# A change to a kernel

A Trainium2 kernel in raw Bass for eight cores. Each change is traced through the code before it is run; then its result is given, and at the end why.

## The inputs

From the reference program:

~~~python
kernel_name = 'mk_recurrent_d1_jaxref_2048_2eecd5'
~~~

The reference program's inputs, by name, type and shape, before any split over the cores:

~~~text
L0_attn_x: float32 [8, 2048, 2048]
L0_attn_cache_k: float32 [2, 4096, 4, 1, 128]
L0_attn_cache_v: float32 [2, 4096, 4, 1, 128]
L0_attn_wqkv: float32 [3072, 2048]
L0_attn_wo: float32 [2048, 2048]
L0_attn_norm_w: float32 [2048]
L0_ffn_w_gate: float32 [8192, 2048]
L0_ffn_w_up: float32 [8192, 2048]
L0_ffn_w_down: float32 [2048, 8192]
L0_ffn_ln_weight: float32 [8192]
~~~

## The kernel

This version passes the check below. Parts that the changes do not touch are left out, as marked.

~~~python
from contextlib import ExitStack
import numpy as np
import ml_dtypes
import concourse.bass as bass
import concourse.mybir as mybir
from concourse.bass_utils import run_bass_kernel_spmd
# ... lines 7 to 12 stand in the diff
AX = mybir.AxisListType
NCORES = 8
S = 2048
D = 2048
DQK = 3072
DI = 8192
HD = 128
NH = 16
NKV = 4
NT = S // 128
# ... lines 23 to 28 stand in the diff
PI1 = float(np.float32(TPI))
# ... lines 30 to 35 left out
NEL = float(D * DI)
# ... lines 37 to 39 left out
def qkv_schedule():
    seq = [("A", 0), ("V", 0), ("B", 0), ("C", 0), ("X", 0), ("mm", 0), ("A", 1), ("V", 1), ("tab",),
# ... lines 42 to 48 left out
        for back, what in ((3, "C"), (3, "X"), (2, "B"), (1, "V"), (0, "A")):
# ... lines 50 to 61 left out
def att_schedule(k):
    seq = [("sc", 0)]
# ... lines 64 to 66 left out
    for hh in range(4 * NH):
# ... lines 68 to 70 left out
        if qb > 0:
            seq += [(what, qb - 1, j) for what, j in slots.get(h, [])]
            if h >= 4:
                first = sum(many[:h - 4])
                seq += [("wo", qb - 1, n // 4, n % 4) for n in range(first, first + many[h - 4])]
            for _ in range(2):
                if k < 128:
                    seq.append(("piece", k))
                    k += 1
        seq.append(("pv", hh))
# ... lines 81 to 87 stand in the diff
BATCH = {}
for _item in QKV + ATT:
    if _item[0] in ("X", "ot"):
# ... lines 91 to 95 left out
NBATCH_QKV = sum(k[0] in ("X", "tp") for k in BATCH)
def fills_before(hh):
    qb, h = divmod(hh, NH)
# ... lines 99 to 104 stand in the diff
        self.n = 0
class Chain:
    def __init__(self, eng, own):
        self.eng, self.own, self.last = eng, own, None
    def wait(self):
        if self.last is not None:
            self.eng.wait_ge(self.last.h, self.last.n)
    def done(self, inst, sem=None):
        sem = sem or self.own
        inst.then_inc(sem.h, 1)
        sem.n += 1
        self.last = sem
SEMS = (
    "dve act c_ident c_neg c_norm c_freq c_tpos red sin tab vset "
# ... lines 119 to 140 stand in the diff
        return nc.dram_tensor(name, shape, dt, kind=kind).ap()
    x_d = dram("x", [S, D], F32, "ExternalInput")
    wqkvT_d = dram("wqkvT", [D, DQK], F32, "ExternalInput")
    woT_d = dram("woT", [D, D], F32, "ExternalInput")
    wg_d = dram("wg", [NB, 128, NF * 512], F32, "ExternalInput")
    wu_d = dram("wu", [NB, 128, NF * 512], F32, "ExternalInput")
    wd_d = dram("wd", [NI, 128, D], F32, "ExternalInput")
# ... lines 148 to 158 left out
    xf_d = dram("xf", [NT, 128, D], BF16, "Internal")
    qT_d = dram("qT", [4, 128, 4, S], BF16, "Internal")
    sA_d = dram("sA", [S, D], BF16, "Internal")
    h_d = dram("h", [NT, 128, DI], BF16, "Internal")
    dw_d = dram("dw", [128, NI, D], F8, "Internal")
# ... lines 164 to 181 stand in the diff
        return stat[name][:, i:i + 1]
    arena = nc.alloc_sbuf_tensor("arena", [128, ARENA // 2], BF16)
    places = {}
    def at(name, off, cols, dt):
        key = (name, off, cols)
        if key not in places:
# ... lines 188 to 193 stand in the diff
        return at("v", VT + t * 1032, 516, BF16).rearrange("p (g n) -> p g n", n=129)[:, :, 0:128]
    def v129(c, g):
        return at("v", VT + c * 1032 + g * 258, 129, BF16)
# ... lines 197 to 203 stand in the diff
        return at("xf", XF + t * 4096 + f * 256, 128, BF16)
# ... lines 205 to 208 left out
    def prob(hh, c, c0, n):
# ... lines 210 to 223 stand in the diff
        return banks[i].ap()[:, c0:c0 + n] if i >= 4 else quad.ap()[:, i * 512 + c0:i * 512 + c0 + n]
# ... lines 225 to 230 left out
    GM = [(g, m) for g in range(3) for m in range(6)]
# ... lines 232 to 254 stand in the diff
        def load_piece(k):
            e.dma_start(wp(k), wsrc(k)).then_inc(s[f"pc_in{k % 2}"].h, 16)
        def load_q(k):
# ... lines 258 to 263 stand in the diff
        e.dma_start(freq, bass.AP(freq_d.tensor, 0, [[0, 128], [1, 64]])).then_inc(s["c_freq"].h, 16)
        e.dma_start(tpos, tpos_d).then_inc(s["c_tpos"].h, 16)
        e.dma_start(neg, neg_d).then_inc(s["c_neg"].h, 16)
# ... lines 267 to 269 left out
        for item in QKV:
# ... lines 271 to 273 left out
            elif item[0] == "X":
                t = item[1]
                e.wait_ge(s["tev"].h, BATCH[item + (1,)] + 1)
                e.dma_start(xf_d[t], at("xft", XF + t * 4096, 2048, BF16)).then_inc(s["xf_st"].h, 16)
            elif item[0] == "tp":
                t, m = UNITS[item[1]]
                ts = GROUPS[GROUP_OF[t]]
                if m < 4 and t == ts[-1]:
# ... lines 282 to 284 left out
                    e.dma_start(qT_d[m][:, :, ts[0] * 128:ts[0] * 128 + n], src).then_inc(
# ... lines 286 to 293 left out
        e.wait_ge(s["mm"].h, len(UNITS))
# ... lines 295 to 297 left out
        for item in ATT:
# ... lines 299 to 302 left out
            elif item[0] == "piece":
                e.wait_ge(s["pc"].h, item[1] + 1)
# ... lines 305 to 312 stand in the diff
                e.wait_ge(s["woe"].h, wo_n + 1)
                e.dma_start(sA_d[t * 128:(t + 1) * 128, o * 512:(o + 1) * 512],
                            at("sas", SAS + (wo_n % 4) * 1024, 512, BF16)).then_inc(s[f"sa_st{wo_n % 4}"].h, 16)
                wo_n += 1
# ... lines 317 to 364 stand in the diff
            e.dma_start(at("hr", HR, DI, BF16), h_d[t]).then_inc(s["hr_in"].h, 16)
            if t > 0:
                finish(e, s, t - 1)
        finish(e, s, NT - 1)
# ... lines 369 to 377 stand in the diff
            i = k % 2
            if k >= 2:
                e.wait_ge(s["osum"].h, k - 1)
                e.dma_start(out_d[((k - 2) // 4) * 128:((k - 2) // 4 + 1) * 128, ((k - 2) % 4) * 512:((k - 2) % 4 + 1) * 512],
                            at("xr", XR + i * 2048, 512, F32)).then_inc(s[f"out_st{i}"].h, 16)
# ... lines 383 to 387 left out
            if k == NT * 4 - 1:
                for z in (k - 1, k):
                    e.wait_ge(s["osum"].h, z + 1)
                    e.dma_start(out_d[t * 128:(t + 1) * 128, (z % 4) * 512:(z % 4 + 1) * 512],
                                at("xr", XR + (z % 2) * 2048, 512, F32)).then_inc(s[f"out_st{z % 2}"].h, 16)
# ... lines 393 to 403 left out
        done = 0
# ... lines 405 to 426 left out
        for nb in range(NB):
# ... lines 428 to 431 left out
    def tensor_program(e, s):
# ... lines 433 to 443 left out
        for item in QKV:
# ... lines 445 to 476 left out
        for item in ATT:
# ... lines 478 to 519 left out
            elif item[0] == "wo":
# ... lines 521 to 526 left out
                else:
                    e.wait_ge(s["woe"].h, max(wo_n - 3, 48))
                    e.wait_ge(s["ex"].h, fills_before(64))
                    dst = wo_n % 4
                e.wait_ge(s["tev"].h, BATCH[("ot", qb, j, 1)] + 1)
                e.wait_ge(s[f"wo_in{k % 2}"].h, (k // 2 + 1) * 32)
                for f in range(NF):
                    mm = e.matmul(bank(dst), at("qof", QOF + j * 4096 + f * 256, 128, BF16),
                                  at("wo", WO + (k % 2) * 16384 + f * 1024, 512, BF16),
                                  start=(f == 0), stop=(f == NF - 1))
                mm.then_inc(s["wom"].h, 1)
                wo_n += 1
                if wo_n == 48:
                    e.wait_ge(s["wsum"].h, 1)
# ... lines 541 to 576 stand in the diff
            if n >= 2:
                e.wait_ge(s["htev"].h, n - 1)
            for i in range(8):
                mm = e.transpose(banks[6 + n % 2].ap().bitcast(BF16)[:, i * 128:(i + 1) * 128],
                                 at("hb", HB + ((b // 2) % 2) * 4096 + ((b % 2) * 8 + i) * 256, 128, BF16), ident)
            mm.then_inc(s["htm"].h, 1)
        for b in range(8):
            turn(0, b)
        for t in range(NT):
            e.wait_ge(s["htev"].h, 8 * (t + 1))
            for half in range(2):
# ... lines 588 to 603 stand in the diff
            c.wait()
            c.done(v.tensor_tensor(tmp, r, r, ALU.mult))
# ... lines 606 to 611 left out
        def tables():
# ... lines 613 to 615 left out
            ki = at("ki", TMP + 4096, 1024, I16)
            r = [at("ared", TMP + 6144 + i * 4096, 1024, F32) for i in range(2)]
            c.wait()
            c.done(v.tensor_tensor(ang.rearrange("p (t n) -> p t n", n=64),
                                   bass.AP(tpos.tensor, 0, [tpos.ap[0], [1, NT], [0, 64]]),
                                   bass.AP(freq.tensor, 0, [freq.ap[0], [0, NT], [1, 64]]), ALU.mult))
            for half in range(2):
                if half == 1:
                    c.wait()
                    c.done(v.tensor_scalar(ang, ang, HPI1, HPI2, ALU.add, ALU.add))
# ... lines 626 to 642 left out
            c.done(v.tensor_scalar_mul(ct, ct, st("c_ax", t)))
            c.done(v.tensor_scalar_mul(stb, stb, st("c_ax", t)))
# ... lines 645 to 650 left out
        for item in QKV:
# ... lines 652 to 656 left out
                c.done(v.tensor_reduce(st("c_min", t), xt(t), axis=AX.X, op=ALU.min))
# ... lines 658 to 661 left out
                c.done(v.tensor_single_scalar(m, st("c_sum", t), 1.0 / D, ALU.mult))
# ... lines 663 to 665 left out
                c.done(v.scalar_tensor_tensor(st("c_t2", t), st("c_ssq", t), 1.0 / D, t1, ALU.mult, ALU.subtract),
                       s["var"])
# ... lines 668 to 676 left out
                c.done(v.scalar_tensor_tensor(t1, st("c_min", t), -1.0, m, ALU.mult, ALU.add))
                c.wait()
                c.done(v.scalar_tensor_tensor(t2, st("c_max", t), m, t1, ALU.subtract, ALU.max))
# ... lines 680 to 684 left out
                c.done(v.tensor_scalar(st("c_sp", t), t2, 127.0, r, ALU.mult, ALU.mult))
                c.wait()
                c.done(v.tensor_scalar(st("c_bp", t), m, st("c_sp", t), -1.0, ALU.mult, ALU.mult), s["spb"])
# ... lines 688 to 701 left out
            elif what == "rope":
# ... lines 703 to 710 left out
                v.wait_ge(s["mm"].h, i + 1)
# ... lines 712 to 723 left out
            elif what == "tp":
# ... lines 725 to 728 left out
                src = tbank(BATCH[item])[:, 0:512].rearrange("p (h n) -> p h n", n=128)
                if m == 4:
                    dst = at("kTall", KT, NKV * S, BF16).rearrange("p (h n) -> p h n", n=S)[:, :, t * 128:(t + 1) * 128]
                else:
# ... lines 733 to 735 left out
                    dst = at("qs", QS + (stores % 2) * 6144, 4 * n, BF16).rearrange("p (h n) -> p h n", n=n)[
# ... lines 737 to 742 stand in the diff
        for item in ATT:
            what = item[0]
            if what == "pv":
                hh = item[1]
                qb, h = divmod(hh, NH)
                for jp in range(2):
# ... lines 749 to 753 left out
                    dst = ob(qb, 2 * jp, 4096).rearrange("p (j n) -> p j n", n=2048)[:, :, h * 128:(h + 1) * 128]
# ... lines 755 to 765 left out
                c.done(v.tensor_scalar(st("o_t2", n), st("o_ssq", n), 1.0 / D, 1e-5, ALU.mult, ALU.add), s["ovar"])
# ... lines 767 to 776 left out
                c.done(v.tensor_scalar(t1, st("o_sp", n), r, 1e-5, ALU.mult, ALU.max))
                c.wait()
                c.done(v.tensor_single_scalar(st("o_ax", n), t1, INV127, ALU.mult))
                c.done(v.reciprocal(t2, t1))
                c.wait()
                c.done(v.tensor_scalar(st("o_sp", n), t2, 127.0, r, ALU.mult, ALU.mult))
# ... lines 783 to 788 left out
            elif what == "ot":
                _, qb, j = item
                if qb > 0 and j == 0:
# ... lines 792 to 797 stand in the diff
# ... lines 798 to 802 left out
                if wo_n == 48:
# ... lines 804 to 809 left out
                    c.done(v.reciprocal(wsc[:, 2:4], wsc[:, 0:2]), s["wsc"])
# ... lines 811 to 869 stand in the diff
        c.done(v.reduce_max(stat["h_mx"], hmx.rearrange("p (t n) -> p t n", n=NB), axis=AX.X))
        c.wait()
        c.done(v.tensor_scalar(t2, stat["h_ss"], 1.0 / DI, 1e-6, ALU.mult, ALU.add), s["hvar"])
        v.wait_ge(s["hrr"].h, 1)
        small_rsqrt(r, t2, t1)
        c.wait()
        c.done(v.tensor_tensor(t1, stat["h_mx"], r, ALU.mult))
# ... lines 877 to 881 left out
        c.done(v.scalar_tensor_tensor(stat["h_sp"], t2, 127.0, r, ALU.mult, ALU.mult))
        c.wait()
        c.done(v.tensor_scalar(stat["h_ad"], t1, INV127, wsc[:, 4:5], ALU.mult, ALU.mult), s["hsp"])
        def turned(t, b):
            n = t * 8 + b
            v.wait_ge(s["htm"].h, n + 1)
            if b == 0 and t >= 2:
                v.wait_ge(s["dm"].h, 2 * (t - 1))
            c.done(v.tensor_copy(at("hfb", HF + (t % 2) * 16384 + b * 2048, 1024, BF16),
                                 banks[6 + n % 2].ap().bitcast(BF16)), s["htev"])
        def quantize(t, q):
            n = t * 4 + q
            if q == 0:
                v.wait_ge(s["hr_in"].h, (t + 1) * 16)
            c.wait()
            c.done(v.tensor_scalar_mul(at("hi", HI, 2048, I16), at("hrq", HR + q * 4096, 2048, BF16), st("h_sp", t)))
            if n >= 2:
                v.wait_ge(s["htm"].h, (n - 1) * 2)
            c.wait()
            c.done(v.tensor_copy(at("hbq", HB + (n % 2) * 4096, 2048, BF16), at("hi", HI, 2048, I16)), s["hb"])
        def combine(t, n):
# ... lines 903 to 905 left out
            v.wait_ge(s["gsil"].h, k + 1)
            v.wait_ge(s[f"sa_in{i}"].h, (k // 2 + 1) * 16)
            c.done(v.tensor_tensor(go, go, sa, ALU.mult))
# ... lines 909 to 915 stand in the diff
# ... lines 916 to 932 left out
    def scalar_program(a, s):
        c = Chain(a, s["act"])
# ... lines 935 to 940 stand in the diff
# ... lines 941 to 953 left out
            elif what == "tab":
                for half in range(2):
                    a.wait_ge(s["red"].h, half + 1)
# ... lines 957 to 980 left out
        a.wait_ge(s["mm"].h, len(UNITS))
# ... lines 982 to 984 left out
        for item in ATT:
            what = item[0]
            if what == "sc":
# ... lines 988 to 991 left out
                for fill in range(2 * qb + 2):
# ... lines 993 to 997 left out
                    else:
                        for half in range(2):
                            cc = (fill - 2 * qb) * 2 + half
                            w = 512 - cc * 128
                            c.done(a.activation(prob(hh, 4 * qb + cc, cc * 128, w),
                                                bank((n % 2) * 2 + half, cc * 128, w), ACT.Exp, scale=SCALE),
# ... lines 1004 to 1009 stand in the diff
                a.wait_ge(s["pve"].h, 32 * (qb + 1))
                c.wait()
                c.done(a.activation(at("sq", SQ, D, BF16), ob(qb, j), ACT.Square, accum_out=st("o_ssq", n)), s["osq"])
                a.wait_ge(s["ovar"].h, n + 1)
# ... lines 1014 to 1065 stand in the diff
        c.done(a.activation(stat["h_r"], stat["h_r"], ACT.Exp, scale=-0.5), s["hrr"])
        a.wait_ge(s["hsp"].h, 1)
        for t in range(NT):
            for n in range(4):
                k = t * 4 + n
                a.wait_ge(s["dm"].h, 2 * t + n // 2 + 1)
# ... lines 1072 to 1090 left out
        base = h * HD
# ... lines 1092 to 1114 left out
~~~

## The check

Each version is built for the chip and then run in the instruction-level simulator with its race detector on. The run must end, and the outputs must be finite and agree with the reference within bounds. A version can fail by a data race, a semaphore race, a deadlock, NaN or inf, wrong values, a read of memory that it has not written, or a refusal by the build. The simulator fills memory that was never written with NaN and refuses most reads of bytes that still belong to an earlier tile. The race detector takes semaphore waits and drains, with what follows from them, as order. Queue order serves between TensorE's matmuls and transposes, except in the row-tile case below; on another engine it does not order a compute instruction's write after an earlier compute instruction's read, whatever the distance. It also counts as data races, when nothing orders them, two engines on one PSUM bank and 32-partition quadrant, reads included; two matmuls from different row tiles of one tiling mode into one bank and quadrant; and two Pool instructions in which different Q7 cores both read or both write the same 16 partitions, the cores being counted from each operand's start partition. A wait on an engine's compute instruction covers its earlier compute instructions. Most reads of SBUF or PSUM bytes last written under another tensor's name are refused, padding included.

## Change 1, to the kernel above

~~~diff
--- before.py
+++ after.py
@@ -7,6 +7,7 @@
 F32 = mybir.dt.float32
 BF16 = mybir.dt.bfloat16
 I16 = mybir.dt.int16
+F16 = mybir.dt.float16
 F8 = mybir.dt.float8e4
 ALU = mybir.AluOpType
 ACT = mybir.ActivationFunctionType
@@ -23,6 +24,7 @@
 NF = D // 128
 NI = DI // 128
 NB = DI // 512
+NQD = NB * 8
 INV127 = float(np.float32(1.0) / np.float32(127.0))
 SCALE = float(np.float32(1.0) / np.sqrt(np.float64(HD)).astype(np.float32))
 TPI = 2 * np.pi
@@ -81,7 +83,9 @@
     seq += [("piece", i) for i in range(k, 128)]
     seq += [("onA", 3, 0), ("onA", 3, 1), ("onB", 3, 0), ("ot", 3, 0), ("onA", 3, 2), ("onB", 3, 1), ("ot", 3, 1),
             ("onA", 3, 3), ("onB", 3, 2), ("ot", 3, 2), ("onB", 3, 3), ("ot", 3, 3)]
-    seq += [("wo", 3, n // 4, n % 4) for n in range(16)]
+    for n in range(16):
+        seq += [("wo", 3, n // 4, n % 4), ("first", n)]
+    seq += [("sums", p) for p in range(4)]
     return seq
 QKV, NPQ = qkv_schedule()
 ATT = att_schedule(NPQ)
@@ -99,6 +103,27 @@
     return sum(NH * (2 * b + 2) for b in range(qb)) + h * (2 * qb + 2)
 def unit_evictions(i):
     return sum(UNITS[n][1] < 5 for n in range(i + 1)), sum(UNITS[n][1] == 5 for n in range(i + 1))
+MADE = {}
+for _q in range(NQD + 1):
+    _names = [("P1", _q), ("P2", _q)] if _q < NQD else []
+    _names += [("P4", _q - 1), ("P3", _q - 1)] if _q > 0 else []
+    _names += [("P6", _q), ("P5", _q), ("P7", _q)] if _q < NQD else []
+    for _n in _names:
+        MADE[_n] = len(MADE) + 1
+def quad_pieces(q):
+    nb, p = divmod(q, 8)
+    out = [("w", nb + 1, i // 4, i % 4) for i in (2 * p, 2 * p + 1)] if nb + 1 < NB else []
+    if q < 56:
+        out += [("s", i) for i in range(q * 128 // 56, (q + 1) * 128 // 56)]
+    elif 57 <= q < 120:
+        out += [("d", i) for i in range((q - 57) * 128 // 63, (q - 56) * 128 // 63)]
+    return out
+FIRST = [("w", 0, i // 4, i % 4) for i in range(16)]
+PIECES = FIRST + [p for q in range(NQD) for p in quad_pieces(q)]
+PNO = {p: n for n, p in enumerate(PIECES)}
+CNO = {p: n for n, p in enumerate(p for p in PIECES if p[0] != "s")}
+def pieces_done(n):
+    return sum(p[0] != "s" for p in PIECES[:n]), sum(p[0] == "s" for p in PIECES[:n])
 class Sem:
     def __init__(self, handle):
         self.h = handle
@@ -119,22 +144,24 @@
     "x_in0 x_in1 xs var rr spb xi xb tmm tev xf_st wq_in0 wq_in1 mm evq evv rot qs_st0 qs_st1 "
     "pc_in0 pc_in1 pc qh_in0 qh_in1 qh_in2 scm ex pvm pve osq ovar orr oxi oq wo_in0 wo_in1 wom woe "
     "sa_st0 sa_st1 sa_st2 sa_st3 wsum wtm wsc "
-    "xf_in fp_in0 fp_in1 fp_in2 fp_in3 ci tern gm um silu hprod hsq hln h_st0 h_st1 h_st2 h_st3 lnw_in0 lnw_in1 "
-    "dsum dtm dwsc d8 d8_st0 d8_st1 "
-    "hvar hrr hsp dw_in0 dw_in1 dw_in2 dw_in3 dw_in4 dw_in5 dw_in6 dw_in7 hr_in hb htm htev dm gsil "
+    "xa_in0 xa_in1 xa_in2 xa_in3 xa_in4 xa_in5 xa_in6 xa_in7 asum fp_in0 fp_in1 fp_in2 fp_in3 ci tern t1 t2 t3 t4 "
+    "prod cp1 cp2 cp3 si0 si1 g0 u1 u0 hprod hsq hln h_st0 h_st1 h_st2 lnw_in0 lnw_in1 "
+    "dsum dtot dtm dwsc d8 d8_st0 d8_st1 "
+    "hvar hrr hsp dw_in0 dw_in1 dw_in2 dw_in3 dw_in4 dw_in5 dw_in6 dw_in7 dw_in8 hr_in hb htm htev dm gsil "
     "xr_in0 xr_in1 sa_in0 sa_in1 osum out_st0 out_st1"
 ).split()
 KT, VT, WP = 0, 16384, 32896
 XF, WQ, XT, XI, XB, QS, RT, RQ, CT, ST = 49280, 114816, 147584, 163968, 168064, 172160, 184448, 188544, 191616, 195712
 TMP = 131200
-PR, QH, OB, QOF, WO, OI, QO, SQ, SAS, NRM = 49280, 82048, 94336, 127104, 143488, 176256, 180352, 184448, 188544, 192640
-X2 = [t * 4096 for t in range(8)] + [49280 + t * 4096 for t in range(8)]
-TW = [82048, 98432, 114816, 131200]
-FP = [WP, WP + 8192, 147584, 155776]
-D8, CI, SG, HS, LNW, HSQ = 163968, 196736, 188544, 190592, 194688, 168064
-DW = [82048, 98432, 0, 16384, 49280, 65664, 114816, 131200]
-HF, HR, HI, HB, XR, SA, GO = 147584, WP, 180352, 184448, 192640, 196736, 198784
-ARENA = 204928
+PR, QH, OB, QOF, WO, OI, QO, SQ, SAS, NRM = 49280, 82048, 94336, 127104, 143488, 176256, 180352, 184448, 188544, 200704
+XA = [49280 + p * 14336 for p in range(3)] + [94336 + p * 14336 for p in range(5)]
+WB = [0, 166016]
+FP = [WP, WP + 4096, WP + 8192, WP + 12288]
+HS, SG0, D8, CI, SB, LNW, SG1 = 28672, 31744, 92288, 194688, 198784, 204928, 206976
+DWO = [f * 2048 for f in range(14)] + [XA[i // 7] + (i % 7) * 2048 for i in range(50)]
+HF, HR, HI, HB, XR, SA, GO = 153728, WP, 194688, 186496, 198784, 202880, 204928
+ARENA = 208064
+EARLY = 204928
 def build_program():
     nc = bass.Bass("TRN2", target_bir_lowering=False)
     def dram(name, shape, dt, kind):
@@ -164,18 +191,14 @@
     def small(name, cols, dt=F32):
         return nc.alloc_sbuf_tensor(name, [128, cols], dt).ap()
     ident = small("ident", 128, BF16)
-    neg = small("neg", 128, BF16)
     onesq = small("onesq", 128)
-    freq = small("freq", 64)
-    tpos = small("tpos", NT)
-    names = ("c_sum c_ssq c_max c_min c_m c_t1 c_t2 c_r c_ax c_sp c_bp c_ag c_au "
-             "o_ssq o_r o_ax o_sp o_t1 o_t2 h_ss h_mx h_r h_ax h_sp h_t1 h_t2 h_ad").split()
+    names = "c_ax c_ag c_au o_ssq o_r o_ax o_sp o_t1 o_t2 h_ss h_mx h_r h_ax h_sp h_t1 h_t2 h_ad".split()
     stat = {n: small(n, NT) for n in names}
     o_inv = small("o_inv", 4)
     hss = small("hss", NT * NB)
     hmx = small("hmx", NT * NB)
     wacc = small("wacc", 128)
-    dacc = small("dacc", 64)
+    dacc = small("dacc", 128)
     wtot = small("wtot", 4)
     wsc = small("wsc", 8)
     def st(name, i):
@@ -188,6 +211,11 @@
             a = arena.ap()[:, off // 2:off // 2 + cols * (4 if dt == F32 else 1 if dt == F8 else 2) // 2]
             places[key] = a if dt == BF16 else a.bitcast(dt)
         return places[key]
+    for i, n in enumerate("c_sum c_ssq c_max c_min c_m c_t1 c_t2 c_r c_sp c_bp".split()):
+        stat[n] = at(n, EARLY + i * 64, NT, F32)
+    tpos = at("tpos", EARLY + 640, NT, F32)
+    freq = at("freq", EARLY + 704, 64, F32)
+    neg = at("neg", EARLY + 960, 128, BF16)
     def kT(g, c):
         return at("kT", KT + (g * S + c * 128) * 2, 128, BF16)
     def vdst(t):
@@ -197,7 +225,7 @@
     def wp(k):
         return at("wp", WP + (k % 2) * 8192, 2048, F32)
     def fp(k):
-        return at("fp", FP[k % 4], 2048, F32)
+        return at("fp", FP[k % 4], 1024, F32)
     def xt(t):
         return at("xt", XT + (t % 2) * 8192, 2048, F32)
     def xf(t, f):
@@ -210,14 +238,19 @@
         return at("pr", PR + (hh % 2) * 16384 + c * 1024 + c0 * 2, n, BF16)
     def ob(qb, j, n=2048):
         return at("ob", OB + (qb % 2) * 16384 + j * 4096, n, BF16)
-    def x2(t, f):
-        return at("x2", X2[t] + f * 256, 128, BF16)
-    def tw(nb, w, f):
-        return at("tw", TW[(nb % 2) * 2 + w] + f * 1024, 512, BF16)
+    def xa(p, i, f=0, n=128):
+        return at("xa", XA[p] + i * 2048 + f * 256, n, BF16 if i < 3 else F16)
+    def wb(nb, i, f=0, n=512):
+        return at("wb", WB[nb % 2] + i * 4096 + f * 512, n, F8)
     def hs(k):
-        return at("hs", HS + (k % 4) * 1024, 512, BF16)
+        return at("hs", HS + (k % 3) * 1024, 512, BF16)
+    def sb(i):
+        return at("sb", SB + i * 2048, 512, F32)
+    def unit(k):
+        q, i = divmod(k, 2)
+        return q // 8, 2 * (q % 8) + 1 - i
     def dw(f, n):
-        return at("dw", DW[f // 8] + (f % 8) * 2048 + n * 512, 512, F8)
+        return at("dw", DWO[f] + n * 512, 512, F8)
     banks = [nc.alloc_psum_tensor(f"bank{i}", [128, 512], F32) if i >= 4 else None for i in range(8)]
     quad = nc.alloc_psum_tensor("quad", [128, 2048], F32)
     def bank(i, c0=0, n=512):
@@ -232,23 +265,11 @@
     def wsrc(k):
         w, i = divmod(k, 64)
         return (wg_d, wu_d)[w][i // 4][:, (i % 4) * 2048:(i % 4 + 1) * 2048]
-    def next_pieces(nb, t):
-        out = []
-        if t % 2 == 1 and nb + 1 < NB:
-            out.append(("w", nb + 1, t // 8, (t // 2) % 4))
-        if t % 2 == 0:
-            out.append(("s", nb * 8 + t // 2) if nb < 8 else ("d", (nb - 8) * 8 + t // 2))
-        return out
-    FIRST = [("w", 0, w, q) for w in range(2) for q in range(4)]
-    PIECES = FIRST + [p for nb in range(NB) for t in range(NT) for p in next_pieces(nb, t)]
-    PNO = {p: n for n, p in enumerate(PIECES)}
-    CNO = {p: n for n, p in enumerate(p for p in PIECES if p[0] != "s")}
     def psrc(p):
         if p[0] == "w":
-            return (wg_d, wu_d)[p[2]][p[1]][:, p[3] * 2048:(p[3] + 1) * 2048]
-        return wd_d[p[1]]
-    def pieces_done(n):
-        return sum(p[0] != "s" for p in PIECES[:n]), sum(p[0] == "s" for p in PIECES[:n])
+            _, nb, j, r = p
+            return (wg_d, wu_d)[r % 2][nb][:, ((r // 2) * 4 + j) * 1024:((r // 2) * 4 + j + 1) * 1024]
+        return wd_d[p[1] // 2][:, (p[1] % 2) * 1024:(p[1] % 2 + 1) * 1024]
     def sync_program(e, s):
         def load_x(t):
             e.dma_start(xt(t), x_d[t * 128:(t + 1) * 128, :]).then_inc(s[f"x_in{t % 2}"].h, 16)
@@ -258,6 +279,21 @@
             qb, hg = divmod(k, 4)
             dst = at("qh", QH + (k % 3) * 4096, 2048, BF16).rearrange("p (h n) -> p h n", n=512)
             e.dma_start(dst, qT_d[hg][:, :, qb * 512:(qb + 1) * 512]).then_inc(s[f"qh_in{k % 3}"].h, 16)
+        def load_fp(n):
+            if n >= 4:
+                cis, sums = pieces_done(n - 3)
+                e.wait_ge(s["ci"].h, cis)
+                if sums:
+                    e.wait_ge(s["dsum"].h, sums)
+            e.dma_start(fp(n), psrc(PIECES[n])).then_inc(s[f"fp_in{n % 4}"].h, 16)
+        def load_xa(p):
+            for dst, src in ((xa(p, 0, 0, 2048), xf_d[2 * p]), (xa(p, 2, 0, 1024), xf_d[2 * p + 1][:, 1024:2048]),
+                             (at("a21", XA[p] + 6 * 2048, 1024, BF16), xf_d[2 * p + 1][:, 0:1024])):
+                e.dma_start(dst, src).then_inc(s[f"xa_in{p}"].h, 16)
+        def load_dw(g):
+            f0, f1 = (0, 14) if g == 0 else (7 * g + 7, min(7 * g + 14, NI))
+            e.dma_start(at("dwg", DWO[f0], (f1 - f0) * D, F8).rearrange("p (f n) -> p f n", n=D),
+                        dw_d[:, f0:f1, :]).then_inc(s[f"dw_in{g}"].h, 16)
         load_x(0)
         load_x(1)
         e.dma_start(ident, ident_d).then_inc(s["c_ident"].h, 16)
@@ -305,8 +341,8 @@
                 if item[1] + 2 < 128:
                     load_piece(item[1] + 2)
                 elif item[1] == 127:
-                    for n in range(2):
-                        e.dma_start(fp(n), psrc(PIECES[n])).then_inc(s[f"fp_in{n}"].h, 16)
+                    for n in range(4):
+                        load_fp(n)
             elif item[0] == "wo":
                 _, qb, o, j = item
                 t = qb * 4 + j
@@ -317,48 +353,43 @@
                 if item[1:] == (3, 0, 0):
                     e.wait_ge(s["pvm"].h, 128)
                     e.wait_ge(s["pve"].h, 128)
-                    for t2 in range(NT):
-                        e.dma_start(at("x2t", X2[t2], 2048, BF16), xf_d[t2]).then_inc(s["xf_in"].h, 16)
+                    for p in range(4):
+                        load_xa(p)
+            elif item[0] == "first" and item[1] + 4 < 16:
+                load_fp(item[1] + 4)
+        for n in range(16, 20):
+            load_fp(n)
         e.wait_ge(s["wom"].h, 64)
-        def load_fp(n):
-            if n >= 4:
-                cis, sums = pieces_done(n - 3)
-                e.wait_ge(s["ci"].h, max(cis, 1))
-                if sums:
-                    e.wait_ge(s["dsum"].h, sums)
-            e.dma_start(fp(n), psrc(PIECES[n])).then_inc(s[f"fp_in{n % 4}"].h, 16)
-        for n in range(2, len(FIRST) + 2):
-            load_fp(n)
-        n = len(FIRST) + 2
-        for nb in range(NB):
-            for t in range(NT):
-                for p in next_pieces(nb, t):
+        for p in range(4, 8):
+            load_xa(p)
+        n = 20
+        for q in range(NQD + 2):
+            if q >= 2:
+                store_h(e, s, 2 * q - 4)
+                store_h(e, s, 2 * q - 3)
+            if q < NQD:
+                for p in quad_pieces(q):
                     if n < len(PIECES):
                         load_fp(n)
                         n += 1
-                k = nb * NT + t
-                if k >= 1:
-                    store_h(e, s, k - 1)
-                if t % 2 == 1 and nb >= 8:
-                    f = (nb - 8) * 8 + t // 2
-                    e.wait_ge(s["d8"].h, f + 1)
-                    e.dma_start(dw_d[:, f, :], at("d8", D8 + (f % 2) * 2048, 2048, F8)).then_inc(
-                        s[f"d8_st{f % 2}"].h, 16)
-        store_h(e, s, NB * NT - 1)
-        for i in range(2):
-            e.wait_ge(s[f"d8_st{i}"].h, 32 * 16)
-        for g in range(8):
-            if g < 2:
-                e.wait_ge(s["um"].h, (NB - 1) * NT)
-                e.wait_ge(s["gm"].h, (NB - 1) * NT)
-            else:
-                e.wait_ge(s["um"].h, NB * NT)
-            e.dma_start(at("dwg", DW[g], 16384, F8).rearrange("p (f n) -> p f n", n=D),
-                        dw_d[:, g * 8:(g + 1) * 8, :]).then_inc(s[f"dw_in{g}"].h, 16)
+                for p in quad_pieces(q):
+                    if p[0] == "d":
+                        i = p[1]
+                        e.wait_ge(s["d8"].h, i + 1)
+                        e.dma_start(dw_d[:, i // 2, (i % 2) * 1024:(i % 2 + 1) * 1024],
+                                    at("d8", D8 + (i % 2) * 1024, 1024, F8)).then_inc(s[f"d8_st{i % 2}"].h, 16)
+            if q == 120:
+                for i in range(2):
+                    e.wait_ge(s[f"d8_st{i}"].h, 64 * 16)
+            if 120 <= q <= NQD:
+                e.wait_ge(s["prod"].h, MADE[("P3", q - 1)])
+                load_dw(q - 120)
+        for i in range(3):
+            e.wait_ge(s[f"h_st{i}"].h, (NB * NT - i + 2) // 3 * 16)
         for i in range(4):
-            e.wait_ge(s[f"h_st{i}"].h, NB * NT // 4 * 16)
             e.wait_ge(s[f"sa_st{i}"].h, 16 * 16)
         e.wait_ge(s["ci"].h, len(CNO))
+        e.wait_ge(s["hsq"].h, NB * NT)
         for t in range(NT):
             if t > 0:
                 e.wait_ge(s["hb"].h, 4 * t)
@@ -369,9 +400,9 @@
         for i in range(2):
             e.wait_ge(s[f"out_st{i}"].h, NT * 2 * 16)
     def store_h(e, s, k):
-        nb, t = divmod(k, NT)
+        nb, t = unit(k)
         e.wait_ge(s["hln"].h, k + 1)
-        e.dma_start(h_d[t][:, nb * 512:(nb + 1) * 512], hs(k)).then_inc(s[f"h_st{k % 4}"].h, 16)
+        e.dma_start(h_d[t][:, nb * 512:(nb + 1) * 512], hs(k)).then_inc(s[f"h_st{k % 3}"].h, 16)
     def finish(e, s, t):
         for n in range(4):
             k = t * 4 + n
@@ -541,36 +572,57 @@
                     e.wait_ge(s["woe"].h, 48)
                     e.matmul(bank(6, 0, 2), onesq, wtot[:, 0:2], start=True, stop=True).then_inc(s["wtm"].h, 1)
         e.wait_ge(s["woe"].h, 64)
-        e.wait_ge(s["wsc"].h, 1)
         e.wait_ge(s["tev"].h, NBATCH)
-        e.wait_ge(s["xf_in"].h, NT * 16)
-        for nb in range(NB):
-            for t in range(NT):
-                k = nb * NT + t
-                gi, ui = (2 * k) % 8, (2 * k + 1) % 8
-                if t == 0:
-                    e.wait_ge(s["tern"].h, tern_before(nb, 0))
-                if k >= 4:
-                    e.wait_ge(s["silu"].h, k - 3)
-                for f in range(NF):
-                    mm = e.matmul(bank(gi), x2(t, f), tw(nb, 0, f), start=(f == 0), stop=(f == NF - 1))
-                mm.then_inc(s["gm"].h, 1)
-                if t == 0:
-                    e.wait_ge(s["tern"].h, tern_before(nb, 1))
-                if k >= 4:
-                    e.wait_ge(s["hprod"].h, k - 3)
-                for f in range(NF):
-                    mm = e.matmul(bank(ui), x2(t, f), tw(nb, 1, f), start=(f == 0), stop=(f == NF - 1))
-                mm.then_inc(s["um"].h, 1)
-                if k == 8 * NT:
-                    e.wait_ge(s["dsum"].h, 65)
-                    e.wait_ge(s["silu"].h, k - 2)
-                    e.wait_ge(s["hprod"].h, k - 2)
-                    e.matmul(bank((2 * k + 2) % 8, 0, 1), onesq, wtot[:, 2:3], start=True, stop=True).then_inc(
-                        s["dtm"].h, 1)
-                    e.wait_ge(s["dwsc"].h, 1)
-        e.wait_ge(s["silu"].h, NB * NT)
+        def product(name, q, dst, a, b, start):
+            nb, p = divmod(q, 8)
+            for f in range(8):
+                mm = e.matmul(bank(dst), xa(p, a, f), wb(nb, b, f), start=(start and f == 0), stop=(f == 7),
+                              skip_group_check=not start)
+            mm.then_inc(s["prod"].h, 1)
+        for q in range(NQD + 1):
+            nb, p = divmod(q, 8)
+            x, y, w = q % 2, 2 + q % 2, 4 + q % 2
+            if q < NQD:
+                if nb == 0:
+                    e.wait_ge(s[f"xa_in{p}"].h, 48)
+                    e.wait_ge(s["asum"].h, 4 * p + 4)
+                if p == 0:
+                    e.wait_ge(s["tern"].h, 16 * (nb + 1))
+                if q >= 2:
+                    e.wait_ge(s["si1"].h, q - 1)
+                product("P1", q, x, 0, 0, True)
+                if q >= 2:
+                    e.wait_ge(s["si0"].h, q - 1)
+                product("P2", q, y, 1, 1, True)
+            if q > 0:
+                if q % 8 == 1:
+                    e.wait_ge(s["t4"].h, 4 * ((q - 1) // 8 + 1))
+                e.wait_ge(s["cp3"].h, q)
+                product("P4", q - 1, 1 - x, 2, 6, False)
+                e.wait_ge(s["u1"].h, q)
+                product("P3", q - 1, 4 + (q - 1) % 2, 6, 2, False)
+            if q < NQD:
+                if p == 0:
+                    e.wait_ge(s["t2"].h, 4 * (nb + 1))
+                e.wait_ge(s["cp1"].h, q + 1)
+                product("P6", q, x, 4, 4, False)
+                if p == 0:
+                    e.wait_ge(s["t1"].h, 4 * (nb + 1))
+                if q >= 2:
+                    e.wait_ge(s["hprod"].h, 2 * q - 2)
+                product("P5", q, w, 3, 3, True)
+                if p == 0:
+                    e.wait_ge(s["t3"].h, 4 * (nb + 1))
+                e.wait_ge(s["cp2"].h, q + 1)
+                product("P7", q, x, 5, 5, False)
+            if q == 56:
+                e.wait_ge(s["dtot"].h, 1)
+                e.matmul(bank(6, 0, 1), onesq, wtot[:, 2:3], start=True, stop=True).then_inc(s["dtm"].h, 1)
+        e.wait_ge(s["si1"].h, NQD)
+        e.wait_ge(s["si0"].h, NQD)
         e.wait_ge(s["hprod"].h, NB * NT)
+        e.wait_ge(s["hsq"].h, NB * NT)
+        e.wait_ge(s["dwsc"].h, 1)
         def turn(t, b):
             n = t * 8 + b
             e.wait_ge(s["hb"].h, t * 4 + b // 2 + 1)
@@ -588,16 +640,14 @@
                 if t > 0:
                     e.wait_ge(s["gsil"].h, (t - 1) * 4 + half * 2 + 2)
                 for f in range(NI):
-                    if t == 0 and half == 0 and f % 8 == 0:
-                        e.wait_ge(s[f"dw_in{f // 8}"].h, 16)
+                    if t == 0 and half == 0 and f in (0, 14, 21, 28, 35, 42, 49, 56, 63):
+                        e.wait_ge(s[f"dw_in{max(f // 7 - 1, 0)}"].h, 16)
                     for n in range(2):
                         mm = e.matmul(bank(half * 2 + n), at("hf", HF + (t % 2) * 16384 + f * 256, 128, BF16),
                                       dw(f, half * 2 + n), start=(f == 0), stop=(f == NI - 1))
                     if t + 1 < NT and f % 16 == 15:
                         turn(t + 1, half * 4 + f // 16)
                 mm.then_inc(s["dm"].h, 1)
-    def tern_before(nb, w):
-        return CNO[("w", nb, w, 3)] + 1 - sum(p[0] == "d" for p in PIECES[:PNO[("w", nb, w, 3)]])
     def vector_program(v, s):
         c = Chain(v, s["dve"])
         def small_rsqrt(r, x, tmp):
@@ -737,6 +787,37 @@
                         :, :, (t - ts[0]) * 128:(t - ts[0] + 1) * 128]
                     stores += t == ts[-1]
                 c.done(v.tensor_copy(dst, src), s["tev"])
+        def clip(p):
+            n = CNO[p]
+            v.wait_ge(s["ci"].h, n + 1)
+            src = at("ci", CI + (n % 2) * 2048, 1024, I16)
+            if p[0] == "w":
+                _, nb, j, r = p
+                if nb >= 2 and j + r == 0:
+                    v.wait_ge(s["prod"].h, MADE[("P3", 8 * nb - 9)])
+                dst, sem = wb(nb, (0, 5, 1, 2)[r], 2 * j, 1024), s["tern"]
+            else:
+                i = p[1]
+                if i >= 2:
+                    v.wait_ge(s[f"d8_st{i % 2}"].h, (i // 2) * 16)
+                dst, sem = at("d8", D8 + (i % 2) * 1024, 1024, F8), s["d8"]
+            c.wait()
+            c.done(v.tensor_scalar(dst, src, 1.0, -1.0, ALU.min, ALU.max, saturate=False), sem)
+        def differ(sem, nb, j, out, a, b):
+            c.wait()
+            c.done(v.tensor_tensor(wb(nb, out, 2 * j, 1024), wb(nb, a, 2 * j, 1024), wb(nb, b, 2 * j, 1024),
+                                   ALU.subtract, saturate=False), s[sem])
+        def sums(p):
+            a11, a12, a22 = (xa(p, i, 0, 1024) for i in range(3))
+            s1, s2, s3, s4 = (xa(p, i, 0, 1024) for i in range(3, 7))
+            a21 = at("a21", XA[p] + 6 * 2048, 1024, BF16)
+            v.wait_ge(s[f"xa_in{p}"].h, 48)
+            c.done(v.tensor_tensor(s1, a21, a22, ALU.add), s["asum"])
+            c.done(v.tensor_tensor(s3, a11, a21, ALU.subtract), s["asum"])
+            c.wait()
+            c.done(v.tensor_tensor(s2, s1, a11, ALU.subtract), s["asum"])
+            c.wait()
+            c.done(v.tensor_tensor(s4, a12, s2, ALU.subtract), s["asum"])
         v.wait_ge(s["xf_st"].h, NT * 16)
         v.wait_ge(s["mm"].h, len(UNITS))
         wo_n = 0
@@ -792,6 +873,17 @@
                     v.wait_ge(s["wom"].h, 16 * qb)
                 for half in range(2):
                     evict(BATCH[item + (half,)], at("qofh", QOF + j * 4096 + half * 2048, 1024, BF16), 1024)
+            elif what == "first":
+                j, r = divmod(item[1], 4)
+                clip(FIRST[item[1]])
+                if r == 1:
+                    differ("t1", 0, j, 3, 5, 0)
+                elif r == 3:
+                    differ("t2", 0, j, 4, 2, 3)
+                    differ("t3", 0, j, 5, 2, 5)
+                    differ("t4", 0, j, 6, 1, 4)
+            elif what == "sums":
+                sums(item[1])
             elif what == "wo":
                 _, qb, o, j = item
                 v.wait_ge(s["wom"].h, wo_n + 1)
@@ -811,59 +903,72 @@
                     c.done(v.tensor_scalar_mul(stat["c_ag"], stat["c_ax"], wsc[:, 0:1]))
                     c.done(v.tensor_scalar_mul(stat["c_au"], stat["c_ax"], wsc[:, 1:2]))
                     c.wait()
-        def clip(p):
-            n = CNO[p]
-            v.wait_ge(s["ci"].h, n + 1)
-            src = at("ci", CI + (n % 2) * 4096, 2048, I16)
-            if p[0] == "w":
-                _, nb, w, q = p
-                if nb >= 2:
-                    v.wait_ge(s["um" if w else "gm"].h, (nb - 1) * NT)
-                c.done(v.tensor_scalar(at("twq", TW[(nb % 2) * 2 + w] + q * 4096, 2048, BF16), src, 1.0, -1.0,
-                                       ALU.min, ALU.max), s["tern"])
-            else:
-                f = p[1]
-                if f >= 2:
-                    v.wait_ge(s[f"d8_st{f % 2}"].h, (f // 2) * 16)
-                c.done(v.tensor_scalar(at("d8", D8 + (f % 2) * 2048, 2048, F8), src, 1.0, -1.0,
-                                       ALU.min, ALU.max, saturate=False), s["d8"])
         def weigh(k):
-            nb, t = divmod(k, NT)
+            nb, t = unit(k)
+            if k % 16 == 0:
+                v.wait_ge(s[f"lnw_in{nb % 2}"].h, (nb // 2 + 1) * 16)
             v.wait_ge(s["hsq"].h, k + 1)
+            c.wait()
             c.done(v.tensor_tensor(hs(k), hs(k), at("lnw", LNW + (nb % 2) * 1024, 512, BF16), ALU.mult), s["hln"])
             c.wait()
             c.done(v.reduce_max(hmx[:, t * NB + nb:t * NB + nb + 1], hs(k), axis=AX.X, apply_absolute_value=True))
+        def times(k, up, sg):
+            if k >= 3:
+                v.wait_ge(s[f"h_st{k % 3}"].h, (k // 3) * 16)
+            c.wait()
+            c.done(v.scalar_tensor_tensor(hs(k), up, st("c_au", unit(k)[1]), sg, ALU.mult, ALU.mult), s["hprod"])
         for i in range(4):
             v.wait_ge(s[f"sa_st{i}"].h, 16 * 16)
         v.wait_ge(s["wom"].h, 64)
-        for p in FIRST:
-            clip(p)
-        for nb in range(NB):
-            for t in range(NT):
-                k = nb * NT + t
-                v.wait_ge(s["um"].h, k + 1)
-                v.wait_ge(s["silu"].h, k + 1)
-                if k >= 4:
-                    v.wait_ge(s[f"h_st{k % 4}"].h, (k // 4) * 16)
-                c.wait()
-                c.done(v.scalar_tensor_tensor(hs(k), bank((2 * k + 1) % 8), st("c_au", t),
-                                              at("sg", SG + (k % 2) * 1024, 512, BF16), ALU.mult, ALU.mult), s["hprod"])
-                if t == 0:
-                    v.wait_ge(s[f"lnw_in{nb % 2}"].h, (nb // 2 + 1) * 16)
-                if k >= 1:
-                    weigh(k - 1)
-                if k == 8 * NT - 1:
-                    v.wait_ge(s["dsum"].h, 64)
-                    c.done(v.reduce_sum(wtot[:, 2:3], dacc, axis=AX.X), s["dsum"])
-                if k == 8 * NT:
-                    v.wait_ge(s["dtm"].h, 1)
-                    c.done(v.tensor_scalar(wsc[:, 4:5], bank((2 * k + 2) % 8, 0, 1), 1.0 / NEL, 1e-5, ALU.mult, ALU.max))
-                    c.wait()
-                    c.done(v.reciprocal(wsc[:, 5:6], wsc[:, 4:5]), s["dwsc"])
-                for p in next_pieces(nb, t):
-                    if p[0] != "s":
-                        clip(p)
-        weigh(NB * NT - 1)
+        for q in range(NQD + 2):
+            nb, p = divmod(q, 8)
+            if 1 <= q <= NQD:
+                v.wait_ge(s["cp3"].h, q)
+                v.wait_ge(s["prod"].h, MADE[("P7", q - 1)])
+                c.wait()
+                c.done(v.tensor_tensor(sb(2), bank(4 + (q - 1) % 2), sb(2), ALU.add), s["u1"])
+            if q >= 2:
+                weigh(2 * q - 4)
+                weigh(2 * q - 3)
+            if p % 2 == 0 and 2 <= q <= NQD - 8:
+                wnb, j = nb + (p > 0), (p // 2 - 1) % 4
+                differ("t3", wnb, j, 5, 2, 5)
+                differ("t4", wnb, j, 6, 1, 4)
+            if q < NQD:
+                y = bank(2 + q % 2)
+                v.wait_ge(s["prod"].h, MADE[("P2", q)])
+                v.wait_ge(s["cp1"].h, q + 1)
+                c.wait()
+                c.done(v.tensor_tensor(y, y, sb(0), ALU.add), s["g0"])
+            if 1 <= q <= NQD:
+                v.wait_ge(s["si1"].h, q)
+                times(2 * q - 2, sb(2), at("sg1", SG1, 512, BF16))
+                w = bank(4 + (q - 1) % 2)
+                v.wait_ge(s["prod"].h, MADE[("P3", q - 1)])
+                v.wait_ge(s["cp2"].h, q)
+                c.wait()
+                c.done(v.tensor_tensor(w, w, sb(1), ALU.add), s["u0"])
+                v.wait_ge(s["si0"].h, q)
+                times(2 * q - 1, w, at("sg0", SG0, 512, BF16))
+            if q < NQD:
+                for z in quad_pieces(q):
+                    if z[0] != "s":
+                        clip(z)
+                if nb + 1 < NB:
+                    if p % 2 == 0:
+                        differ("t1", nb + 1, p // 2, 3, 5, 0)
+                    else:
+                        differ("t2", nb + 1, p // 2, 4, 2, 3)
+            if q < 4:
+                sums(q + 4)
+            if q == 56:
+                v.wait_ge(s["dsum"].h, 128)
+                c.done(v.reduce_sum(wtot[:, 2:3], dacc, axis=AX.X), s["dtot"])
+                v.wait_ge(s["dtm"].h, 1)
+                c.wait()
+                c.done(v.tensor_scalar(wsc[:, 4:5], bank(6, 0, 1), 1.0 / NEL, 1e-5, ALU.mult, ALU.max))
+                c.wait()
+                c.done(v.reciprocal(wsc[:, 5:6], wsc[:, 4:5]), s["dwsc"])
         r, t1, t2 = stat["h_r"], stat["h_t1"], stat["h_t2"]
         c.wait()
         c.done(v.reduce_sum(stat["h_ss"], hss.rearrange("p (t n) -> p t n", n=NB), axis=AX.X))
@@ -909,7 +1014,7 @@
             v.wait_ge(s[f"xr_in{i}"].h, (k // 2 + 1) * 16)
             c.wait()
             c.done(v.tensor_tensor(xr, xr, go, ALU.add), s["osum"])
-        v.wait_ge(s["um"].h, NB * NT)
+        v.wait_ge(s["prod"].h, len(MADE))
         for q in range(4):
             quantize(0, q)
             turned(0, 2 * q)
@@ -935,6 +1040,21 @@
         def sum_piece(k):
             a.wait_ge(s[f"pc_in{k % 2}"].h, (k // 2 + 1) * 16)
             c.done(a.activation(wp(k), wp(k), ACT.Abs, accum_out=wacc[:, k:k + 1]), s["pc"])
+        def round_piece(p):
+            n, k = PNO[p], CNO[p]
+            a.wait_ge(s[f"fp_in{n % 4}"].h, (n // 4 + 1) * 16)
+            if k >= 2:
+                prior = [x for x, z in CNO.items() if z < k - 1]
+                nw = sum(x[0] == "w" for x in prior)
+                a.wait_ge(s["tern"].h, nw)
+                if k - 1 - nw:
+                    a.wait_ge(s["d8"].h, k - 1 - nw)
+            sc = wsc[:, 5:6] if p[0] == "d" else wsc[:, 2 + p[3] % 2:3 + p[3] % 2]
+            c.done(a.activation(at("ci", CI + (k % 2) * 2048, 1024, I16), fp(n), ACT.Copy, scale=sc), s["ci"])
+        def sum_down(p):
+            n = PNO[p]
+            a.wait_ge(s[f"fp_in{n % 4}"].h, (n // 4 + 1) * 16)
+            c.done(a.activation(fp(n), fp(n), ACT.Abs, accum_out=dacc[:, p[1]:p[1] + 1]), s["dsum"])
         for item in QKV:
             what = item[0]
             if what == "A":
@@ -1004,6 +1124,10 @@
                                    s["ex"] if half else None)
             elif what == "piece":
                 sum_piece(item[1])
+            elif what == "first":
+                if item[1] == 0:
+                    a.wait_ge(s["wsc"].h, 1)
+                round_piece(FIRST[item[1]])
             elif what == "onA":
                 _, qb, j = item
                 n = qb * 4 + j
@@ -1014,52 +1138,52 @@
                 c.done(a.activation(st("o_r", n), st("o_t2", n), ACT.Ln))
                 c.wait()
                 c.done(a.activation(st("o_r", n), st("o_r", n), ACT.Exp, scale=-0.5), s["orr"])
-        def round_piece(p):
-            n, k = PNO[p], CNO[p]
-            a.wait_ge(s[f"fp_in{n % 4}"].h, (n // 4 + 1) * 16)
-            if k >= 2:
-                m = k - 1
-                prior = [x for x, z in CNO.items() if z < m]
-                nw = sum(x[0] == "w" for x in prior)
-                a.wait_ge(s["tern"].h, nw)
-                if m - nw:
-                    a.wait_ge(s["d8"].h, m - nw)
-            sc = wsc[:, 5:6] if p[0] == "d" else wsc[:, 2 + p[2]:3 + p[2]]
-            c.done(a.activation(at("ci", CI + (k % 2) * 4096, 2048, I16), fp(n), ACT.Copy, scale=sc), s["ci"])
-        def sum_down(p):
-            n = PNO[p]
-            a.wait_ge(s[f"fp_in{n % 4}"].h, (n // 4 + 1) * 16)
-            c.done(a.activation(fp(n), fp(n), ACT.Abs, accum_out=dacc[:, p[1]:p[1] + 1]), s["dsum"])
         def square(k):
-            nb, t = divmod(k, NT)
+            nb, t = unit(k)
             a.wait_ge(s["hprod"].h, k + 1)
             c.wait()
-            c.done(a.activation(at("hsqd", HSQ, 512, BF16), hs(k), ACT.Square,
-                                accum_out=hss[:, t * NB + nb:t * NB + nb + 1]), s["hsq"])
-        a.wait_ge(s["wsc"].h, 1)
-        for p in FIRST:
-            round_piece(p)
+            c.done(a.activation(bank(7), hs(k), ACT.Square, accum_out=hss[:, t * NB + nb:t * NB + nb + 1]), s["hsq"])
+        def copy(i, q, name, free, n):
+            a.wait_ge(s["prod"].h, MADE[(name, q)])
+            if n > 0:
+                a.wait_ge(s[free].h, n)
+            c.done(a.activation(sb(i), bank(q % 2), ACT.Copy), s[f"cp{i + 1}"])
+        def silu(i, q, src):
+            c.done(a.activation(at("sg", (SG0, SG1)[i], 512, BF16), src, ACT.Silu,
+                                scale=st("c_ag", 2 * (q % 8) + i)), s[f"si{i}"])
+        def pieces(q, half):
+            z = quad_pieces(q)
+            for p in z[:2] if half == 0 else z[2:]:
+                if p[0] == "s":
+                    sum_down(p)
+                else:
+                    if p == ("d", 0):
+                        a.wait_ge(s["dwsc"].h, 1)
+                    round_piece(p)
         a.wait_ge(s["wom"].h, 64)
         for i in range(4):
             a.wait_ge(s[f"sa_st{i}"].h, 16 * 16)
-        for nb in range(NB):
-            for t in range(NT):
-                k = nb * NT + t
-                a.wait_ge(s["gm"].h, k + 1)
-                if k >= 2:
-                    a.wait_ge(s["hprod"].h, k - 1)
-                c.done(a.activation(at("sg", SG + (k % 2) * 1024, 512, BF16), bank((2 * k) % 8), ACT.Silu,
-                                    scale=st("c_ag", t)), s["silu"])
-                if k >= 1:
-                    square(k - 1)
-                for p in next_pieces(nb, t):
-                    if p[0] == "s":
-                        sum_down(p)
-                    else:
-                        if p == ("d", 0):
-                            a.wait_ge(s["dwsc"].h, 1)
-                        round_piece(p)
-        square(NB * NT - 1)
+        for q in range(NQD + 1):
+            if q < NQD:
+                copy(0, q, "P1", "g0", q)
+            if q >= 1:
+                a.wait_ge(s["prod"].h, MADE[("P4", q - 1)])
+                if q >= 2:
+                    a.wait_ge(s["hprod"].h, 2 * q - 3)
+                silu(1, q - 1, bank((q - 1) % 2))
+            if q < NQD:
+                pieces(q, 0)
+                copy(1, q, "P6", "u0", q)
+                a.wait_ge(s["g0"].h, q + 1)
+                if q >= 1:
+                    a.wait_ge(s["hprod"].h, 2 * q)
+                silu(0, q, bank(2 + q % 2))
+            if q >= 1:
+                square(2 * q - 2)
+                square(2 * q - 1)
+            if q < NQD:
+                pieces(q, 1)
+                copy(2, q, "P7", "hprod", 2 * q - 1)
         a.wait_ge(s["hvar"].h, 1)
         c.done(a.activation(stat["h_r"], stat["h_t2"], ACT.Ln))
         c.wait()
~~~

### Trace

1. The hunks, in order:
- Constants and schedule: adds `F16` and `NQD` = 128. `att_schedule` gains `("first", n)` and `("sums", p)`.
- `MADE`, `quad_pieces`, `PIECES`: number the products and the 1024-column weight pieces.
- Semaphores: `gm`, `um`, `silu`, `xf_in` and `h_st3` go. `prod`, `cp1..3`, `si0/1`, `g0`, `u0/u1`, `t1..t4`, `asum`, `xa_in*`, `dtot` and `dw_in8` come.
- Layout: `XA`, `WB`, `SB`, `SG0/SG1` and `DWO` are new, `NRM` moves, and `ARENA` is 208064 with `EARLY` at 204928.
- Small tensors: ten `c_*` statistics, `tpos`, `freq` and `neg` become arena views; `dacc` is 128 wide.
- Sync: new `load_fp`, `load_xa`, `load_dw`, `store_h` loop.
- Tensor: seven products per quad on banks 0..5, total on bank 6.
- Vector: `clip`, `differ`, `sums`, the quad loop. Scalar: `copy`, `silu`, `pieces`, and `square` into bank 7.

2. Algebra. `clip` puts r = 0,1,2,3 into slots `(0, 5, 1, 2)`, giving B11, B12, B21 and B22. `differ` makes T1 = B12-B11 (slot 3), T2 = B22-T1 (4), T3 = B22-B12 (in place in 5) and slot 6 = B21-T2 = -T4. `sums` makes S1 = A21+A22, S3 = A11-A21, S2 = S1-A11 and S4 = A12-S2. Bank x holds P1, then +P6, then +P7, then +P4 with the sign already in slot 6, which is C21. y + sb(0) is C11, P5 + sb(2) is C22, and P5+P3 + sb(1) is C12. `unit(k)` gives the odd tile for even k, matching `times(2 * q - 2, sb(2), ...)`. Quantized activations within 127 give sums of at most 508, exact in fp16; the weight values reach 4, exact in fp8. The algebra closes.

3. PSUM order for x. Does an engine read while PE writes? P1(q) is followed by `copy(0)`, P6 waits `cp1` q+1, P7 waits `cp2` q+1, P4 waits `cp3` (value q+1 for product q), `silu(1)` waits P4, and P1(q+2) waits `si1` at q+1. For q=0 and 2: `si1 >= 1`. Closed. On w: P5(2) waits `hprod >= 2`, which covers both units of q=0; P3 waits `u1`. On y: P2(2) waits `si0 >= 1`. Bank 7 has scalar writes with `c.wait()` between them, and `turn` comes after `hsq` 256.

4. Flags. P6, P7, P4 and P3 use start False, and each bank was opened by a full 128-partition `start=True` product. The Trainium skill's PSUM page says the bits stay set until the next `first_mm` on that bank, so they add. Vector writes to y and w come after the last matmul of their group. Closed.

5. Counts. `MADE` at q=1 gives P1, P2, P4(0), P3(0), P6, P5, P7, the PE order. `tern` reaches 16 per block. For block 1, t3 runs at q=2,4,6,8 with j=0,1,2,3. PE at q=8 waits `t3 >= 8` before P7, and vector at q=8 issues the last `differ("t3", ...)` needing only P7(7) and earlier. No cycle. At q=120 the last one gives 64, matching 4*16.

6. Reuse of `wb`. For nb=2 the first clip waits `MADE[("P3", 7)]`, the last product of block 0. WB[0] covers 0..28672 over KT and VT; vector has passed its evictions of all `pvm` by then. WB[1] ends at 194688, where CI starts. XA[0..2] ends at 92288, D8 at 94336, XA[7] at 166016. The first four XA loads wait `pvm` and `pve` 128; the other four wait `wom` 64. Closed on the printed lines.

7. Space, in bytes per partition. Arena 208064. Small: ident 256, onesq 512, 17 statistics 1088, o_inv 16, hss and hmx 2048, wacc 512, dacc 512, wtot 16, wsc 32: 4992. Total 213056. The SBUF page gives 224 KiB less 16 KiB, "≈208 KiB" (212992). The sum is 64 bytes above that rounded figure. The exact limit of the allocator in this build is not shown, so a refusal is possible but not certain. Left open.

8. The views moved to `EARLY`. `tpos = at("tpos", EARLY + 640, NT, F32)` and `freq = at("freq", EARLY + 704, 64, F32)`. Sync fills freq with `e.dma_start(freq, ...)` and tpos with `e.dma_start(tpos, tpos_d)`, through the views, so bytes 205568..205887 are written. Who reads them? `tables()` is not in the diff and builds its operands by hand:
`bass.AP(tpos.tensor, 0, [tpos.ap[0], [1, NT], [0, 64]])` and `bass.AP(freq.tensor, 0, [freq.ap[0], [0, NT], [1, 64]])`.
The second argument is the offset from the start of the tensor. While `tpos` and `freq` were tensors of their own, 0 was their first element. Now `.tensor` is the arena, and `at` carries the place in the view's offset, which these lines discard. Both operands start at arena byte 0, which is KT.

9. Is anything at byte 0 by then? The schedule begins A0, V0, B0, C0, X0, mm0, A1, V1, `("tab",)`. The QKV-phase places XT, XI, XB, XF, WQ and TMP are all from 49280 up, and VT and WP start at 16384 and 32896. KT gets its first write from `tp` with m == 4, an eviction into `kTall` that follows rotation with the tables. So arena bytes 0..255 have no writer on any printed line before the `tensor_tensor` of `tables()`. The angle multiplication reads memory never written, in every run.

10. Do the other moved names have the same trouble? `st(name, i)` slices the view with `[:, i:i + 1]` and keeps its offset. `neg` is loaded through its view; its reading lines are left out. LNW later covers `EARLY` bytes; the loader's wait lines are left out, and that comes long after `tab`.

11. Weighing. The quad pipeline's waits close. Step 7 leaves a possible refusal for 64 bytes against an approximate limit. Step 9 is certain from printed lines: the table builder reads arena bytes 0 onward, unwritten, instead of the loaded frequencies and positions. It comes near the start of execution, before anything the new pipeline does. The forecast is a failure by a read of never-written memory, which could also be reported as NaN.

Verdict before the run: it reads memory that it has not written, or goes out of bounds (chance of passing: 4 in 100).

### Result

The version was refused by the build.

~~~text
AssertionError: ran out of SBUF while allocating tensor arena (dt.bfloat16[128, 104032]); need 208064B, have 207808B (base=21536, top=229344)
  line 1231, in kernel: nc = build_program()
  line 206, in build_program: arena = nc.alloc_sbuf_tensor("arena", [128, ARENA // 2], BF16)
~~~

## Trying a fix

The allocator refuses `arena`: its 208064 bytes exceed the 207808 between base 21536 and top 229344, so 256 are missing. Step 7 left this open. The new layout raised `ARENA` to 208064, and `dacc` grew from 64 to 128 columns; `SG1` ends at 208000, so trimming `ARENA` alone cannot suffice. `wacc` and `dacc` hold 512 bytes each. The vector total of `wacc` precedes `wsc`, which scalar awaits before its first rounding, and `dacc` is filled later, so one tensor serves both. Step 8 holds too: `tables()` addresses offset 0 of `tpos.tensor` and `freq.tensor`, now the arena. `hss` and `hmx` stay idle until the quads; views at their column 0 supply that offset without extra space.

~~~diff
--- before.py
+++ after.py
@@ -199,5 +199,5 @@
     hmx = small("hmx", NT * NB)
     wacc = small("wacc", 128)
-    dacc = small("dacc", 128)
+    dacc = wacc
     wtot = small("wtot", 4)
     wsc = small("wsc", 8)
@@ -214,6 +214,6 @@
     for i, n in enumerate("c_sum c_ssq c_max c_min c_m c_t1 c_t2 c_r c_sp c_bp".split()):
         stat[n] = at(n, EARLY + i * 64, NT, F32)
-    tpos = at("tpos", EARLY + 640, NT, F32)
-    freq = at("freq", EARLY + 704, 64, F32)
+    tpos = hss[:, 0:NT]
+    freq = hmx[:, 0:64]
     neg = at("neg", EARLY + 960, 128, BF16)
     def kT(g, c):
~~~

Dropping 512 bytes puts the base at 21024 and leaves 208320 for the 208064 of `arena`, 256 to spare. All 128 columns of the shared sums are rewritten before the second total, and `tables()` reads loaded values at offset 0 with the views' own partition step. The risks are left-out users of the moved names, the hidden waits of the norm-weight loader over `EARLY`, and a first run of the new quad pipeline, which the refusal had hidden. Chance of passing: 66 in 100.

The patched version passed the check.

The run confirms that the space now suffices and that the shared tensors pass; the patched version was not run on a chip. It cures the fault and adds no wait. It gives up separate `wacc` and `dacc`, and `EARLY` as the place of `tpos` and `freq`; passing the views' own offsets is another mend for step 8. That the total of `wacc` comes before `wsc` rests partly on left-out lines. No run tested the second hunk alone.

## Why change 1 failed

The rule is the allocator's: the tensors of its own and the arena must fit together in one partition's usable bytes. The Trainium skill's SBUF page puts these at about 208 KiB.

The change adds 3136 bytes of arena and 256 of `dacc`. The moves into the arena return 640 + 64 + 256 + 256 = 1216, so the net growth is 2176. Before the change 1920 bytes were spare, which protected the build.

On a chip. The build refuses this version, so no program exists and nothing reaches a chip.

The trace in hindsight. Step 7 reached the right place and did not follow it through. Its sum of 213056 against 212992 is right, yet it called a refusal "possible but not certain" because the exact limit was not shown. It gave that unknown no direction. Alignment, reserve or rounding could only add to the 4992 bytes of printed tensors. The total was already past 224 KiB less 16 KiB, so refusal was the better forecast.

Step 11 then ranked wrongly: a build refusal comes before any read in the simulator, so step 9 could not be met first.

Steps 8 and 9 describe a separate fault that stands in the code. The two `bass.AP` lines drop the view's offset, which was harmless while `tpos` and `freq` were tensors of their own. The patched version leaves those lines alone and makes offset 0 right again, with views at column 0 of `hss` and `hmx`. The effect of the dropped offset was never run.

To carry over. When a change grows the arena and moves small tensors into it, add every remaining allocation in bytes against the SBUF page's 224 KiB less 16 KiB, and treat a total already over that as a refusal, ahead of any fault met at run time. For each tensor moved into a view, check hand-built access patterns that pass offset 0.
